# A change to a kernel

A Trainium2 kernel in Tile for eight cores. Each change is traced through the code before it is run; then its result is given, and at the end why.

## The inputs

From the reference program:

~~~python
kernel_name = 'mk_adj_resnorm_d2_adj_r2_01cb90'
~~~

The reference program's inputs, by name, type and shape, before any split over the cores:

~~~text
x: bfloat16 [128, 128, 128]
adj: bfloat16 [128, 128]
L0_gnn_W1: bfloat16 [256, 128]
L0_gnn_b1: bfloat16 [256]
L0_gnn_g1: bfloat16 [256]
L0_gnn_be1: bfloat16 [256]
L0_gnn_W2: bfloat16 [128, 256]
L0_gnn_b2: bfloat16 [128]
L0_gnn_g2: bfloat16 [128]
L0_gnn_be2: bfloat16 [128]
L1_gnn_Wg0: bfloat16 [128, 128]
L1_gnn_bg0: bfloat16 [128]
L1_gnn_Wg1: bfloat16 [128, 128]
L1_gnn_bg1: bfloat16 [128]
L1_gnn_Wih: bfloat16 [4, 512, 128]
L1_gnn_Whh: bfloat16 [4, 512, 128]
L1_gnn_bih: bfloat16 [4, 512]
L1_gnn_bhh: bfloat16 [4, 512]
~~~

## The kernel

This version passes the check below.

~~~python
from concourse import mybir
from concourse.masks import make_identity
BF = mybir.dt.bfloat16
F32 = mybir.dt.float32
ACT = mybir.ActivationFunctionType
ALU = mybir.AluOpType
AX = mybir.AxisListType
GROUPS = [list(range(8))]
EPS = 1e-5
NB = 16
NG = 4
GB = NB // NG
ROWS = 16384.0
GATE = {"i": (0, 0), "o": (1, 3), "f": (2, 1), "g": (3, 2)}
LAG = 7
def input_shard_spec():
    return {"x": (("core_a", "core_b", "hbm"), None, None)}
def kernel(tc, ins, outs):
    nc = tc.nc
    out = outs[0]
    pe, dve, act, pool = nc.tensor, nc.vector, nc.scalar, nc.gpsimd
    def mm(o, l, r, start, stop=True):
        pe.matmul(o, l, r, start=start, stop=stop, skip_group_check=True)
    with (
        tc.sbuf_pool(name="const", bufs=1) as cp,
        tc.sbuf_pool(name="work", bufs=3) as wp,
        tc.psum_pool(name="psg", bufs=3) as psg,
        tc.psum_pool(name="pss", bufs=2) as pss,
    ):
        def big():
            return psg.tile([128, 1024], F32, name="g")
        def small(shape=None, dt=F32):
            return pss.tile(shape or [128, 512], dt, name="s")
        act.preload_act_table_set("sigmoid_and_others")
        adjn = cp.tile([128, 128], BF, name="adjn")
        nc.sync.dma_start(out=adjn[:], in_=ins["adj"][:, :])
        x = cp.tile([128, NB, 128], BF, name="x")
        for i in range(4):
            eng = nc.scalar if i % 2 == 0 else nc.sync
            eng.dma_start(out=x[:, 4 * i:4 * i + 4, :], in_=ins["x"][4 * i:4 * i + 4].rearrange("b n d -> n b d"))
        w1n = cp.tile([128, 2, 128], BF, name="w1n")
        nc.scalar.dma_start(out=w1n[:], in_=ins["L0_gnn_W1"].rearrange("(c p) d -> p c d", p=128))
        w2n = cp.tile([128, 256], BF, name="w2n")
        nc.sync.dma_start(out=w2n[:], in_=ins["L0_gnn_W2"][:, :])
        wihn = cp.tile([128, 4, 4, 128], BF, name="wihn")
        nc.sync.dma_start(out=wihn[:], in_=ins["L1_gnn_Wih"].rearrange("s (p r) h -> p s r h", r=4))
        idf = cp.tile([128, 128], F32, name="idf")
        make_identity(nc, idf[:])
        idx = cp.tile([128, 129], BF, name="idx")
        dve.memset(idx[:, 128:129], 1.0)
        dve.tensor_copy(idx[:, 0:128], idf[:])
        idb = idx[:, 0:128]
        noti = cp.tile([128, 128], F32, name="noti")
        dve.tensor_scalar(noti[:], idf[:], -1.0, 1.0, op0=ALU.mult, op1=ALU.add)
        mhalf = cp.tile([128, 16], F32, name="mhalf")
        dve.memset(mhalf[:], -0.5)
        onec = cp.tile([128, 1], F32, name="onec")
        dve.memset(onec[:], 1.0)
        yr = cp.tile([128, NB, 132], BF, name="yr")
        dve.memset(yr[:, :, 128:129], 1.0)
        vec = cp.tile([6, 128], BF, name="vec")
        nc.gpsimd.dma_start(out=vec[0:2, :], in_=ins["L0_gnn_g1"].rearrange("(c p) -> c p", p=128))
        nc.gpsimd.dma_start(out=vec[2:4, :], in_=ins["L0_gnn_be1"].rearrange("(c p) -> c p", p=128))
        nc.gpsimd.dma_start(out=vec[4:5, :], in_=ins["L0_gnn_g2"].rearrange("(c p) -> c p", p=128))
        nc.gpsimd.dma_start(out=vec[5:6, :], in_=ins["L0_gnn_be2"].rearrange("(c p) -> c p", p=128))
        ap = small([128, 129])
        mm(ap[:], adjn[:], idx[:], True)
        junk = cp.tile([128, 128], F32, name="junk")
        dg = cp.tile([128, 2], F32, name="dg")
        dve.scalar_tensor_tensor(junk[:], adjn[:], 1.0, noti[:], ALU.mult, ALU.mult, accum_out=dg[:, 0:1])
        dve.scalar_tensor_tensor(dg[:, 1:2], ap[:, 128:129], 1.0, dg[:, 0:1], ALU.add, ALU.add)
        dinv = cp.tile([128, 1], F32, name="dinv")
        pool.tensor_tensor(dinv[:], dg[:, 1:2], mhalf[:, 0:1], ALU.pow)
        ant = cp.tile([128, 128], F32, name="ant")
        dve.tensor_tensor(ant[:], ap[:, 0:128], idf[:], ALU.add)
        adjT = cp.tile([128, 128], BF, name="adjT")
        dve.tensor_copy(adjT[:], ap[:, 0:128])
        bT = cp.tile([128, 128], BF, name="bT")
        dve.tensor_scalar(bT[:], ant[:], dinv[:], None, op0=ALU.mult)
        for i in range(2):
            ps = big()
            for j in range(2):
                k = 2 * i + j
                mm(ps[:, 512 * j:512 * j + 512], bT[:], x[:, 4 * k:4 * k + 4, :], True)
                o = yr[:, 4 * k:4 * k + 4, 0:128]
                src = ps[:, 512 * j:512 * j + 512].rearrange("p (b d) -> p b d", d=128)
                if j == 0:
                    act.activation(o, src, ACT.Copy, scale=dinv[:, 0:1])
                else:
                    dve.tensor_scalar(o, src, dinv[:], None, op0=ALU.mult)
        gp = small([128, 129])
        for b in range(NB):
            mm(gp[:], yr[:, b, 0:128], yr[:, b, 0:129], b == 0, b == NB - 1)
        ps = small([128, 256], BF)
        for c in range(2):
            pe.transpose(ps[:, 128 * c:128 * c + 128], w1n[:, c, :], idb)
        w1f = cp.tile([128, 256], F32, name="w1f")
        act.copy(w1f[:], ps[:])
        w1t = cp.tile([128, 256], BF, name="w1t")
        act.copy(w1t[:], ps[:])
        gs = cp.tile([128, 129], F32, name="gs")
        dve.tensor_copy(gs[:], gp[:])
        tp = small([128, 260])
        mm(tp[:, 0:256], gs[:, 0:128], w1f[:], True)
        sp = big()
        for c in range(2):
            mm(sp[:, c:c + 1], w1f[:, 128 * c:128 * c + 128], gs[:, 128:129], c == 0)
        pr = cp.tile([128, 256], F32, name="pr")
        dve.tensor_tensor(pr[:], tp[:, 0:256], w1f[:], ALU.mult)
        for c in range(2):
            mm(sp[:, 2 + c:3 + c], pr[:, 128 * c:128 * c + 128], onec[:], False)
        st1 = cp.tile([128, 4], F32, name="st1")
        dve.tensor_scalar(st1[:], sp[:, 0:4], 1.0 / ROWS, None, op0=ALU.mult)
        ev1 = cp.tile([128, 8, 4], F32, name="ev1")
        ev2 = cp.tile([128, 8, 2], F32, name="ev2")
        ev3 = [cp.tile([128, 8, 512], BF, name="ev3_%d" % g) for g in range(NG)]
        with tc.collective(replica_groups=GROUPS, shared_outs=[ev1[:], ev2[:]] + [e[:] for e in ev3], sems=2 + NG) as cc:
            def bcast(dst, src, k):
                inc = cc.remote_dma_broadcast_einops(dst[:], src[:], remote_sem=cc.sems[k], repeat="R p f -> S p R f")
                cc.wait_inc(cc.sems[k], inc, acquire=[dst[:]])
            bcast(ev1, st1, 0)
            cen = cp.tile([128, 128], BF, name="cen")
            dve.tensor_scalar(cen[:], idf[:], 1.0 / 128, None, op0=ALU.subtract)
            dmat = cp.tile([128, 128], F32, name="dmat")
            dve.tensor_scalar(dmat[:], idf[:], dinv[:], None, op0=ALU.mult)
            an = cp.tile([128, 128], F32, name="an")
            dve.tensor_tensor(an[:], adjn[:], idf[:], ALU.add)
            ps = small([128, 128])
            mm(ps[:], an[:], dmat[:], True)
            ahT = cp.tile([128, 128], BF, name="ahT")
            dve.tensor_scalar(ahT[:], ps[:], dinv[:], None, op0=ALU.mult)
            yT = cp.tile([128, NB, 128], BF, name="yT")
            for i in range(4):
                ps = small()
                for b in range(4):
                    mm(ps[:, 128 * b:128 * b + 128], x[:, 4 * i + b, :], ahT[:], True)
                (act.copy if i % 2 else dve.tensor_copy)(
                    yT[:, 4 * i:4 * i + 4, :], ps[:].rearrange("p (b n) -> p b n", n=128))
            ps = small([128, 6], BF)
            pe.transpose(ps[:], vec[:], idb[0:6, 0:6])
            vc = cp.tile([128, 6], F32, name="vc")
            act.copy(vc[:], ps[:])
            def bn_coeffs(ev, n, gam, bet, nm):
                s = cp.tile([128, 2 * n], F32, name=nm + "s")
                dve.tensor_reduce(s[:], ev[:].rearrange("p r f -> p f r"), AX.X, ALU.add)
                m2 = cp.tile([128, n], F32, name=nm + "m2")
                dve.tensor_tensor(m2[:], s[:, 0:n], s[:, 0:n], ALU.mult)
                var = cp.tile([128, n], F32, name=nm + "v")
                dve.scalar_tensor_tensor(var[:], s[:, n:2 * n], EPS, m2[:], ALU.add, ALU.subtract)
                rstd = cp.tile([128, n], F32, name=nm + "r")
                pool.tensor_tensor(rstd[:], var[:], mhalf[:, 0:n], ALU.pow)
                sc = cp.tile([128, n], F32, name=nm + "sc")
                dve.tensor_tensor(sc[:], rstd[:], gam, ALU.mult)
                ms = cp.tile([128, n], F32, name=nm + "ms")
                dve.tensor_tensor(ms[:], s[:, 0:n], sc[:], ALU.mult)
                sh = cp.tile([128, n], F32, name=nm + "sh")
                dve.tensor_tensor(sh[:], bet, ms[:], ALU.subtract)
                return sc, sh
            s1, t1 = bn_coeffs(ev1, 2, vc[:, 0:2], vc[:, 2:4], "b1")
            ps = small([128, 256], BF)
            for c in range(2):
                pe.transpose(ps[:, 128 * c:128 * c + 128], w2n[:, 128 * c:128 * c + 128], idb)
            w2t = cp.tile([128, 2, 128], BF, name="w2t")
            act.copy(w2t[:], ps[:].rearrange("p (c o) -> p c o", c=2))
            hT = cp.tile([128, 2, 2048], BF, name="hT")
            bst = cp.tile([128, 4, 6], F32, name="bst")
            yTf = yT[:].rearrange("p b n -> p (b n)")
            for k in range(4):
                ps = big()
                for c in range(2):
                    mm(ps[:, 512 * c:512 * c + 512], w1t[:, 128 * c:128 * c + 128], yTf[:, 512 * k:512 * k + 512], True)
                act.activation(hT[:, 0, 512 * k:512 * k + 512], ps[:, 0:512], ACT.Relu, bias=t1[:, 0:1], scale=s1[:, 0:1])
                if k % 2 == 0:
                    act.activation(hT[:, 1, 512 * k:512 * k + 512], ps[:, 512:1024], ACT.Relu, bias=t1[:, 1:2], scale=s1[:, 1:2])
                else:
                    tmp = wp.tile([128, 512], BF, name="rl")
                    dve.tensor_scalar(tmp[:], ps[:, 512:1024], s1[:, 1:2], t1[:, 1:2], op0=ALU.mult, op1=ALU.add)
                    dve.tensor_scalar(hT[:, 1, 512 * k:512 * k + 512], tmp[:], 0.0, None, op0=ALU.max)
                po = small()
                for c in range(2):
                    mm(po[:], w2t[:, c, :], hT[:, c, 512 * k:512 * k + 512], c == 0, c == 1)
                dve.bn_stats(bst[:, k, :], po[:])
            mv = cp.tile([128, 2], F32, name="mv")
            dve.bn_aggr(mv[:], bst[:].rearrange("p k s -> p (k s)"))
            st2 = cp.tile([128, 2], F32, name="st2")
            mm2 = cp.tile([128, 1], F32, name="mm2")
            dve.scalar_tensor_tensor(mm2[:], mv[:, 0:1], mv[:, 0:1], mv[:, 1:2], ALU.mult, ALU.add)
            dve.tensor_scalar(st2[:, 0:1], mv[:, 0:1], 0.125, None, op0=ALU.mult)
            dve.tensor_scalar(st2[:, 1:2], mm2[:], 0.125, None, op0=ALU.mult)
            bcast(ev2, st2, 1)
            wg = cp.tile([128, 2, 128], BF, name="wg")
            nc.sync.dma_start(out=wg[:, 0, :], in_=ins["L1_gnn_Wg0"][:, :])
            nc.scalar.dma_start(out=wg[:, 1, :], in_=ins["L1_gnn_Wg1"][:, :])
            whhn = cp.tile([128, 3, 4, 128], BF, name="whhn")
            nc.sync.dma_start(out=whhn[:], in_=ins["L1_gnn_Whh"][1:4].rearrange("s (p r) h -> p s r h", r=4))
            bias2 = cp.tile([128, 16, 128], BF, name="bias2")
            pool.memset(bias2[:], 0.0)
            nc.gpsimd.dma_start(out=bias2[0:1], in_=ins["L1_gnn_bih"].rearrange("s (g p) -> (s g) p", p=128).unsqueeze(0))
            nc.gpsimd.dma_start(out=bias2[1:2], in_=ins["L1_gnn_bhh"].rearrange("s (g p) -> (s g) p", p=128).unsqueeze(0))
            bgb = cp.tile([128, 2, 256], BF, name="bgb")
            pool.memset(bgb[:], 0.0)
            nc.gpsimd.dma_start(out=bgb[:, 0, 128:256], in_=ins["L1_gnn_bg0"].rearrange("(o p) -> o p", o=1).to_broadcast([128, 128]))
            nc.gpsimd.dma_start(out=bgb[:, 1, 128:256], in_=ins["L1_gnn_bg1"].rearrange("(o p) -> o p", o=1).to_broadcast([128, 128]))
            ones = cp.tile([128, 512], BF, name="ones")
            pool.memset(ones[:], 1.0)
            xT = cp.tile([128, NB, 128], BF, name="xT")
            for i in range(2):
                ps = small([128, 1024], BF)
                for b in range(8):
                    pe.transpose(ps[:, 128 * b:128 * b + 128], x[:, 8 * i + b, :], idb)
                (act.copy if i else dve.tensor_copy)(
                    xT[:, 8 * i:8 * i + 8, :], ps[:].rearrange("p (b n) -> p b n", n=128))
            ccw = cp.tile([128, 256], BF, name="ccw")
            dve.tensor_copy(ccw[:, 0:128], cen[:])
            ps = small([128, 128])
            mm(ps[:], cen[:], wg[:, 0, :], True)
            dve.tensor_copy(ccw[:, 128:256], ps[:])
            wihT = cp.tile([128, 4, 512], BF, name="wihT")
            whhT = cp.tile([128, 4, 512], BF, name="whhT")
            for dst, src, s, so in [(wihT, wihn, k, 0) for k in range(4)] + [(whhT, whhn, k, 1) for k in range(1, 4)]:
                ps = small([128, 512], BF)
                for r in range(4):
                    pe.transpose(ps[:, 128 * r:128 * r + 128], src[:, s - so, r, :], idb)
                act.copy(dst[:, s, :].rearrange("h (p r) -> h r p", r=4), ps[:].rearrange("h (r p) -> h r p", r=4))
            s2, t2 = bn_coeffs(ev2, 1, vc[:, 4:5], vc[:, 5:6], "b2")
            w2s = cp.tile([128, 256], BF, name="w2s")
            dve.tensor_scalar(w2s[:], w2n[:], s2[:], None, op0=ALU.mult)
            ps = small()
            for c in range(2):
                mm(ps[:, 256 * c:256 * c + 256], w2s[:, 128 * c:128 * c + 128], ccw[:], True)
            xt2 = cp.tile([128, NB, 128], BF, name="xt2")
            dve.tensor_scalar(xt2[:], xT[:], t2[:], None, op0=ALU.add)
            mz = cp.tile([128, 2, 256], BF, name="mz")
            act.copy(mz[:, 0, :], ps[:, 0:256])
            dve.tensor_copy(mz[:, 1, :], ps[:, 256:512])
            def step(hc, p, j, bs, state):
                nb = len(bs)
                nw = 128 // p
                n = nb * nw
                win = hc[:, bs[0]:bs[0] + nb, 0:nw * p].rearrange("h b (k j) -> h b k j", j=p)
                ps = big()
                per = 256 if n > 128 else 128
                gt = ps[:, 0:4 * per].rearrange("h (s n) -> h s n", s=4)
                names = ["i", "o", "g"] if j == 0 else ["i", "o", "f", "g"]
                seen = set()
                for nm in names:
                    slot, blk = GATE[nm]
                    o = gt[:, slot, 0:n]
                    bank = slot * per // 512
                    w = slice(128 * blk, 128 * blk + 128)
                    mm(o.rearrange("h (b k) -> h b k", b=nb), wihT[:, p - 1, w], win[:, :, :, j], bank not in seen, False)
                    seen.add(bank)
                    mm(o, bias2[:, 4 * (p - 1) + blk, :], ones[:, 0:n], False, j == 0)
                if j:
                    for nm in names:
                        slot, blk = GATE[nm]
                        mm(gt[:, slot, 0:n], whhT[:, p - 1, 128 * blk:128 * blk + 128], state["h"][:, 0:n], False, True)
                ga = wp.tile([128, 4, 256], BF, name="ga", bufs=6)
                ns = 2 if j == 0 else 3
                act.activation(ga[:, 0:ns, 0:n], gt[:, 0:ns, 0:n], ACT.Sigmoid)
                act.activation(ga[:, 3, 0:n], gt[:, 3, 0:n], ACT.Tanh)
                yield
                c = wp.tile([128, 256], BF, name="c", bufs=10)
                if j == 0:
                    dve.tensor_tensor(c[:, 0:n], ga[:, 0, 0:n], ga[:, 3, 0:n], ALU.mult)
                else:
                    fc = wp.tile([128, 256], BF, name="fc", bufs=6)
                    dve.tensor_tensor(fc[:, 0:n], ga[:, 2, 0:n], state["c"][:, 0:n], ALU.mult)
                    ig = wp.tile([128, 256], BF, name="ig", bufs=6)
                    dve.tensor_tensor(ig[:, 0:n], ga[:, 0, 0:n], ga[:, 3, 0:n], ALU.mult)
                    dve.tensor_tensor(c[:, 0:n], ig[:, 0:n], fc[:, 0:n], ALU.add)
                th = wp.tile([128, 256], BF, name="th", bufs=6)
                act.activation(th[:, 0:n], c[:, 0:n], ACT.Tanh)
                if j == p - 1:
                    dve.tensor_tensor(win[:, :, :, j], ga[:, 1, 0:n].rearrange("h (b k) -> h b k", b=nb),
                                      th[:, 0:n].rearrange("h (b k) -> h b k", b=nb), ALU.mult)
                else:
                    h = wp.tile([128, 256], BF, name="h", bufs=10)
                    dve.tensor_tensor(h[:, 0:n], ga[:, 1, 0:n], th[:, 0:n], ALU.mult)
                    state["h"] = h
                state["c"] = c
                yield
            def group(g):
                zv = [big() for _ in range(2)]
                ss = wp.tile([128, 4], F32, name="ss")
                sq = wp.tile([128, 128], BF, name="sq")
                for q in range(4):
                    b = GB * g + q
                    o = zv[q // 2][:, 512 * (q % 2):512 * (q % 2) + 256]
                    mm(o, xt2[:, b, :], ccw[:], True, False)
                    mm(o, hT[:, 0, 128 * b:128 * b + 128], mz[:, 0, :], False, False)
                    mm(o, hT[:, 1, 128 * b:128 * b + 128], mz[:, 1, :], False, True)
                    act.activation(sq[:], o[:, 0:128], ACT.Square, accum_out=ss[:, q:q + 1])
                var = wp.tile([128, 4], F32, name="var")
                dve.tensor_scalar(var[:], ss[:], 1.0 / 128, EPS, op0=ALU.mult, op1=ALU.add)
                rstd = wp.tile([128, 4], F32, name="rstd")
                pool.tensor_tensor(rstd[:], var[:], mhalf[:, 0:4], ALU.pow)
                yield
                zvs = wp.tile([128, 4, 256], BF, name="zvs")
                for q in range(4):
                    o = zv[q // 2][:, 512 * (q % 2):512 * (q % 2) + 256]
                    dve.scalar_tensor_tensor(zvs[:, q, :], o, rstd[:, q:q + 1], bgb[:, 0, :], ALU.mult, ALU.add)
                p1 = small()
                for q in range(4):
                    mm(p1[:, 128 * q:128 * q + 128], zvs[:, q, 128:256], adjT[:], True)
                h1 = wp.tile([128, 512], BF, name="h1")
                dve.tensor_scalar(h1[:], p1[:], 0.0, None, op0=ALU.max)
                yield
                p2 = small()
                for q in range(4):
                    mm(p2[:, 128 * q:128 * q + 128], h1[:, 128 * q:128 * q + 128], wg[:, 1, :], True)
                g1 = wp.tile([128, 4, 128], BF, name="g1")
                dve.tensor_tensor(g1[:], p2[:].rearrange("p (b n) -> p b n", n=128),
                                  bgb[:, 1, 128:256].unsqueeze(1).to_broadcast([128, 4, 128]), ALU.add)
                yield
                p3 = small()
                for q in range(4):
                    mm(p3[:, 128 * q:128 * q + 128], g1[:, q, :], adjT[:], True)
                hc = wp.tile([128, GB, 128], BF, name="hc", bufs=4)
                dve.tensor_scalar(hc[:], p3[:].rearrange("p (b n) -> p b n", n=128), 0.0, None, op0=ALU.max)
                yield
                a, b = step(hc, 1, 0, [0, 1], {}), step(hc, 1, 0, [2, 3], {})
                for _ in range(2):
                    next(a)
                    next(b)
                    yield
                pt = small([128, 512], BF)
                for q in range(4):
                    pe.transpose(pt[:, 128 * q:128 * q + 128], zvs[:, q, 0:128], idb)
                x1T = wp.tile([128, 512], BF, name="x1T", bufs=4)
                dve.tensor_copy(x1T[:], pt[:])
                for p in (2, 3, 4):
                    state = {}
                    for j in range(p):
                        yield from step(hc, p, j, [0, 1, 2, 3], state)
                pf = small()
                hcf = hc[:].rearrange("h b (k r) -> h (b k) r", r=4)
                x1f = x1T[:].rearrange("h (k r) -> h k r", r=4)
                ss = wp.tile([128, 4], F32, name="ss2")
                sq = wp.tile([128, 512], BF, name="sq2")
                for r in range(4):
                    o = pf[:, 128 * r:128 * r + 128]
                    mm(o, x1f[:, :, r], cen[:], True, False)
                    mm(o, hcf[:, :, r], cen[:], False, True)
                act.activation(sq[:], pf[:], ACT.Square)
                dve.tensor_reduce(ss[:], sq[:].rearrange("p (r d) -> p r d", r=4), AX.X, ALU.add)
                var = wp.tile([128, 4], F32, name="var2")
                dve.tensor_scalar(var[:], ss[:], 1.0 / 128, EPS, op0=ALU.mult, op1=ALU.add)
                rstd = wp.tile([128, 4], F32, name="rstd2")
                pool.tensor_tensor(rstd[:], var[:], mhalf[:, 0:4], ALU.pow)
                ob = cp.tile([128, 512], BF, name="ob%d" % g)
                dve.tensor_tensor(ob[:].rearrange("p (r d) -> p r d", r=4), pf[:].rearrange("p (r d) -> p r d", r=4),
                                  rstd[:].unsqueeze(2).to_broadcast([128, 4, 128]), ALU.mult)
                bcast(ev3[g], ob, 2 + g)
                ov = out.rearrange("b n d -> (b n d)").rearrange("(R g p f) -> g p R f", R=8, g=NG, p=128)
                nc.sync.dma_start(out=ov[g], in_=ev3[g][:])
                yield
            gens = [(g, group(g)) for g in range(NG)]
            tick = 0
            while gens:
                for item in list(gens):
                    if tick >= LAG * item[0] and next(item[1], "end") == "end":
                        gens.remove(item)
                tick += 1
~~~

## The check

Each version is built for the chip and then run in the instruction-level simulator with its race detector on. The run must end, and the outputs must be finite and agree with the reference within bounds. A version can fail by a data race, a semaphore race, a deadlock, NaN or inf, wrong values, a read of memory that it has not written, or a refusal by the build. The simulator fills memory that was never written with NaN and refuses most reads of bytes that still belong to an earlier tile. Tile gives a tile its slot at its first write; tiles of one tag take their slots in the order in which the code first writes them, while other ready work may be reordered; a deadlock over slots is found when the kernel is built.

## Change 1, to the kernel above

~~~diff
--- before.py
+++ after.py
@@ -12,7 +12,7 @@
 GB = NB // NG
 ROWS = 16384.0
 GATE = {"i": (0, 0), "o": (1, 3), "f": (2, 1), "g": (3, 2)}
-LAG = 7
+LAG = 0
 def input_shard_spec():
     return {"x": (("core_a", "core_b", "hbm"), None, None)}
 def kernel(tc, ins, outs):
~~~

### Trace

1. The diff has one hunk: `LAG = 7` becomes `LAG = 0`. It is used only in `if tick >= LAG * item[0] and next(item[1], "end") == "end"`. No shape, operand, semaphore or bank count changes. The interleaving of the four `group(g)` generators changes, and with it the code order of first writes in the tags `g`, `s` and every `wp` tag.

2. Loop by hand. Before: group g starts at tick 7g, so group 3 starts at tick 21. After: `tick >= 0` holds for all, so each tick advances groups 0, 1, 2, 3 in turn. Tick 0 is zv/ss/var/rstd, tick 1 zvs/p1/h1, tick 2 p2/g1, tick 3 p3/hc, ticks 4 and 5 the two p=1 steps, tick 6 `pt`, x1T and the first half of step p=2. All four groups finish at the same tick.

3. PSUM tag `g`: `psg` has bufs=3, each tile 4096 bytes or two banks, 6 banks in all; `pss` adds 2, making 8, unchanged. Tick 0 asks for 8 `zv` tiles. Group 0 takes slots 0 and 1, group 1's first takes slot 2, and group 1's second needs group 0's first. Does that already lock? The last reader of group 0's `zv[0]` is `dve.scalar_tensor_tensor(zvs[:, q, :], o, rstd[:, q:q + 1], ...)`, which is tick-1 work. It needs only group 0's `rstd`, `bgb` and a `zvs` slot, none of which depends on group 1. Ready work may be reordered ahead, so slots 0 and 1 do come free. The same chain serves groups 1 and 2. No cycle there.

4. Small `wp` tags of tick 0, bufs=3. Group 3's `ss` and `sq` need group 0's, freed by `var` and by the Square pass itself; `rstd` of group 3 needs group 0's `zvs` pass, reachable as in step 3. Closed.

5. Tag `zvs`: `zvs = wp.tile([128, 4, 256], BF, name="zvs")` carries no bufs override, so the pool's 3 slots apply. First writes in tick 1 are in order z0, z1, z2, z3. z3 must wait for z0 to be released. What are z0's last readers? Besides `mm(p1..., zvs[:, q, 128:256], adjT[:], True)` there is `pe.transpose(pt[:, 128 * q:128 * q + 128], zvs[:, q, 0:128], idb)`, at tick 6. So z3 waits for group 0's `pt` transposes.

6. Can group 0's `pt` be pulled ahead of z3? `pt = small([128, 512], BF)` is in tag `s`, as are p1, p2 and p3, since all come from `small()` with `name="s"`. The code's first-write order is now p1 of groups 0, 1, 2, 3; p2 of 0 to 3; p3 of 0 to 3; then `pt` of group 0, the 13th `s` tile of this section. Tiles of one tag are first written in that order, so `pt` of group 0 follows p1 of group 3, the 4th.

7. p1 of group 3 is first written by a matmul reading `zvs` of group 3, that is z3. The cycle: z3's first write waits for z0's release; that waits for group 0's `pt`; that waits for p1 of group 3; that waits for z3. Reordering cannot break it, because each link is either data or slot order. It does not depend on timing.

8. Does the earlier schedule avoid it? With lag 7, group 0 writes z0 at tick 1 and reads it last at tick 6, while group 1 writes z1 only at tick 8. At most one `zvs` is open across groups, so three slots suffice, and group 3's p1 comes after group 0's `pt` in tag `s`. The lag was what kept the cycle from existing.

9. Remaining tags. `h1` (3 slots): group 3's needs group 0's p2, the 5th `s` tile, whose slot comes from p1 of group 2, freed by h1 of group 2 in the third slot; no cycle by itself. `g1` closes the same way through p3 of group 0. `hc` and `x1T` have bufs=4 for four groups. `ga` has 6 for 8 p=1 tiles; the first are freed by tick-5 work that does not wait on the later ones. `c` has 10. These add nothing.

10. Collective: `bcast(ev3[g], ob, 2 + g)` keeps one semaphore and one buffer per group, and its order over g is unchanged. No new race is visible.

11. Ranking: the `zvs`/`s` slot cycle is certain on every schedule and is met when the slots are assigned, before any value exists. The forecast is a deadlock found at build.

Verdict before the run: it deadlocks (chance of passing: 3 in 100).

### Result

The version deadlocked.

~~~text
concourse.bass_interp.DeadlockException: Deadlock detected!
Tile zvs_563 (needed by I-564, InstTensorScalarPtr from kernel.py::302) is waiting for a slot of tag 'zvs' (without tag= or offset=, a tile's tag is its name) of pool 'work' (bufs=3); all of that tag's slots are held by zvs_527, zvs_539, zvs_551.
If the tiles on a line above must be live at the same time, raise bufs= for their tag or give some of them another tag.
Core 0, ins I-565, InstTensorScalarPtr from kernel.py::302 deadlocked waiting for instruction I-564, InstTensorScalarPtr from kernel.py::302 to start in instruction I-565
Core 0, ins I-567, InstTensorScalarPtr from kernel.py::302 deadlocked waiting for instruction I-566, InstTensorScalarPtr from kernel.py::302 to start in instruction I-567
Core 0, ins I-569, InstMatmult from kernel.py::23 deadlocked waiting for instruction I-564, InstTensorScalarPtr from kernel.py::302 to complete in instruction I-569
Core 0, ins I-570, InstMatmult from kernel.py::23 deadlocked waiting for instruction I-565, InstTensorScalarPtr from kernel.py::302 to complete in instruction I-570
Core 0, ins I-570, InstMatmult from kernel.py::23 deadlocked waiting for instruction I-569, InstMatmult from kernel.py::23 to start in instruction I-570
Core 0, ins I-571, InstMatmult from kernel.py::23 deadlocked waiting for instruction I-569, InstMatmult from kernel.py::23 to start in instruction I-571
Core 0, ins I-572, InstMatmult from kernel.py::23 deadlocked waiting for instruction I-56
~~~

## Trying a fix

Steps 5 to 7 found it. The message's `zvs_563`, needed by I-564, is group 3's tile; `zvs_527`, `zvs_539` and `zvs_551` are those of groups 0 to 2, filling the 3 slots. With `LAG = 0`, four must live until `pt`, so tag `zvs` needs four slots.

~~~diff
--- before.py
+++ after.py
@@ -297,5 +297,5 @@
                 pool.tensor_tensor(rstd[:], var[:], mhalf[:, 0:4], ALU.pow)
                 yield
-                zvs = wp.tile([128, 4, 256], BF, name="zvs")
+                zvs = wp.tile([128, 4, 256], BF, name="zvs", bufs=4)
                 for q in range(4):
                     o = zv[q // 2][:, 512 * (q % 2):512 * (q % 2) + 256]
~~~

Each of the four groups gets its own `zvs`, so p1 of group 3 no longer waits for the first `pt`. The slot costs 2 KiB per partition, which the SBUF total can take. The main risk is a hidden second cycle. `h1` and `g1` advance through the two `s` slots, at most eight `c` or `h` tiles must live together against 10, and `hc` and `x1T` have four. A pass is likely. Chance of passing: 91 in 100.

The patched version passed the check.

The run confirms that a fourth `zvs` slot cures the fault, and no later slot cycle stopped the patched version; it was not run on a chip. The patch keeps `LAG = 0` whole, adds no order and gives up one more slot of SBUF, 2 KiB per partition. Another place to mend is the `pt` transposes with the `x1T` copy: right after `zvs` is written, they would precede `p1` of group 3.

## Why change 1 failed

The rule that decides the case is the stated one on tags: tiles of one tag are first written in code order, so a slot's last reader can itself be queued behind work that needs the slot. Before the change, the lag of 7 ticks put each group's `pt` ahead of the next group's `zvs`. The failing build stops while ordering instructions, so no program exists.

The trace in hindsight. One clause of step 1 is too wide: it says that the code order of first writes changes in every `wp` tag. A tag with one tile per group, `zvs` among them, keeps the order of groups 0 to 3 at either lag, and `rl` is written before the groups start. What changes is the order inside tags with several tiles per group, such as `s`, and the order of one tag's writes against another's. The deciding steps 5 to 7 hold.

The failing run supports steps 3 and 4, which found no earlier lock: the tile reported is the fourth `zvs`, and the other three were placed. It did not test steps 9 and 10, because the build stopped earlier. The patched version did: with the lockstep order kept and only `zvs` given a slot, the later tags locked nowhere and the broadcasts raised no race.

To carry over. When a change alters the stagger of interleaved generators, list for each tag the first write and last reader of every tile by tick, and check that the oldest tile's last reader does not itself wait, through data or through the first-write order of any tag, for work that needs the new slot.
